# Earlier refill of the first expert weight buffers, earlier attention denominators and reordered router logits in a fused attention and MoE kernel

A Trainium2 kernel in raw Bass, reviewed for correctness before it was run.

## The reference

~~~python
import numpy as np
import jax
import jax.numpy as jnp
def _softmax(x, axis=-1):
    return jax.nn.softmax(x, axis=axis)
def _gelu(x):
    return jax.nn.gelu(x, approximate=True)
def _silu(x):
    return jax.nn.silu(x)
def _sigmoid(x):
    return jax.nn.sigmoid(x)
def _layernorm(x, axis=-1, eps=1e-05):
    m = jnp.mean(x, axis=axis, keepdims=True)
    v = jnp.var(x, axis=axis, keepdims=True)
    return (x - m) / jnp.sqrt(v + eps)
def _scatter_add(tgt, idx, src, axis=0):
    return tgt.at[idx].add(src)
def _segment_sum(src, seg, n):
    return jax.ops.segment_sum(src, seg, n)
kernel_name = 'mk_prb_d1_jaxref_r8_d4958e'
def setup_inputs(seed: int=0):
    np.random.seed(seed)
    _w = jnp.asarray
    def _L0_attn_setup():
        import jax, jax.numpy as jnp
        import numpy as np
        H = 16
        EPS_DEN = 1e-06
        def _decay_scan(x, decay, init):
            xT = jnp.moveaxis(x, 2, 0)
            def step(s, xt):
                s = decay * s + xt
                return (s, s)
            _, ys = jax.lax.scan(step, init, xT)
            return jnp.moveaxis(ys, 0, 2)
        def _phi(z):
            return jax.nn.elu(z) + 1.0
        def _reference_tuple_inner(x, w_qkv, w_out, decay_param):
            B, T, Hid = x.shape
            D = Hid // H
            qkv = x @ w_qkv
            q, k, v = jnp.split(qkv, 3, axis=-1)
            def to_bhtd(t):
                return t.reshape(B, T, H, D).transpose(0, 2, 1, 3)
            q = _phi(to_bhtd(q))
            k = _phi(to_bhtd(k))
            v = to_bhtd(v)
            decay = jax.nn.sigmoid(decay_param).reshape(1, H, 1)
            init = jnp.zeros((B, H, D), dtype=x.dtype)
            running_kv = _decay_scan(k * v, decay, init)
            running_ksum = _decay_scan(k, decay, init)
            den = jnp.clip(jnp.sum(q * running_ksum, axis=-1, keepdims=True), EPS_DEN, None)
            out = q * running_kv / den
            out = out.transpose(0, 2, 1, 3).reshape(B, T, Hid) @ w_out
            new_kv = running_kv[:, :, -1, :]
            new_ksum = running_ksum[:, :, -1, :]
            return (out, new_kv, new_ksum)
        key = jax.random.key(seed)
        k1, k2, k3 = jax.random.split(key, 3)
        x = jax.random.normal(k1, (2, 512, 256), dtype=jnp.float32)
        w_qkv = jax.random.normal(k2, (256, 768), dtype=jnp.float32) * 0.02
        w_out = jax.random.normal(k3, (256, 256), dtype=jnp.float32) * 0.02
        decay_param = jnp.full((H,), 0.95, dtype=jnp.float32)
        return {'x': x, 'w_qkv': w_qkv, 'w_out': w_out, 'decay_param': decay_param}
    _L0_attn_in = _L0_attn_setup()
    def _L0_ffn_setup():
        import jax, jax.numpy as jnp
        import numpy as np
        B, S, D, F, E, K = (2, 256, 256, 512, 8, 1)
        def _silu_mul(gu):
            g, u = jnp.split(gu, 2, axis=-1)
            return jax.nn.silu(g) * u
        def _moe_forward(hidden_states, router_w, w_gate_up, w_down, shared_gate_up, shared_down, top_k=K):
            b, s, d = hidden_states.shape
            x = hidden_states.reshape(-1, d)
            router_logits = x @ router_w.T
            topk_vals, topk_ids = jax.lax.top_k(router_logits, top_k)
            gate = jax.nn.sigmoid(topk_vals.astype(jnp.float32)).astype(x.dtype)
            xs = (x[:, None, :] * gate[:, :, None]).reshape(-1, d)
            ids_flat = topk_ids.reshape(-1)
            n_experts = w_gate_up.shape[0]
            def body(acc, inp):
                wg, wd, e = inp
                h = _silu_mul(xs @ wg)
                o = h @ wd
                mask = (ids_flat == e)[:, None]
                return (acc + jnp.where(mask, o, jnp.zeros((), o.dtype)), None)
            acc0 = jnp.zeros_like(xs)
            routed, _ = jax.lax.scan(body, acc0, (w_gate_up, w_down, jnp.arange(n_experts)))
            routed = routed.reshape(-1, top_k, d).sum(1)
            shared = _silu_mul(x @ shared_gate_up) @ shared_down
            return (routed + shared).reshape(b, s, d)
        key = jax.random.key(seed)
        ks = jax.random.split(key, 6)
        scale = 0.02
        return {'hidden_states': jax.random.normal(ks[0], (B, S, D), jnp.float32), 'router_w': jax.random.normal(ks[1], (E, D), jnp.float32) * scale, 'w_gate_up': jax.random.normal(ks[2], (E, D, 2 * F), jnp.float32) * scale, 'w_down': jax.random.normal(ks[3], (E, F, D), jnp.float32) * scale, 'shared_gate_up': jax.random.normal(ks[4], (D, 2 * F), jnp.float32) * scale, 'shared_down': jax.random.normal(ks[5], (F, D), jnp.float32) * scale}
    _L0_ffn_in = _L0_ffn_setup()
    _d = {'L0_attn_x': _L0_attn_in['x'], 'L0_attn_w_qkv': _L0_attn_in['w_qkv'], 'L0_attn_w_out': _L0_attn_in['w_out'], 'L0_attn_decay_param': _L0_attn_in['decay_param'], 'L0_ffn_router_w': _L0_ffn_in['router_w'], 'L0_ffn_w_gate_up': _L0_ffn_in['w_gate_up'], 'L0_ffn_w_down': _L0_ffn_in['w_down'], 'L0_ffn_shared_gate_up': _L0_ffn_in['shared_gate_up'], 'L0_ffn_shared_down': _L0_ffn_in['shared_down']}
    _x0 = _d['L0_attn_x']
    _d['L0_attn_x'] = jax.random.normal(jax.random.fold_in(jax.random.key(seed), 1), (1, 1024, 256), dtype=_x0.dtype)
    del _x0
    return _d
def reference(L0_attn_x, L0_attn_w_qkv, L0_attn_w_out, L0_attn_decay_param, L0_ffn_router_w, L0_ffn_w_gate_up, L0_ffn_w_down, L0_ffn_shared_gate_up, L0_ffn_shared_down):
    def _L0_attn_ref(x, w_qkv, w_out, decay_param):
        import jax, jax.numpy as jnp
        import numpy as np
        H = 16
        EPS_DEN = 1e-06
        def _decay_scan(x, decay, init):
            xT = jnp.moveaxis(x, 2, 0)
            def step(s, xt):
                s = decay * s + xt
                return (s, s)
            _, ys = jax.lax.scan(step, init, xT)
            return jnp.moveaxis(ys, 0, 2)
        def _phi(z):
            return jax.nn.elu(z) + 1.0
        def _reference_tuple_inner(x, w_qkv, w_out, decay_param):
            B, T, Hid = x.shape
            D = Hid // H
            qkv = x @ w_qkv
            q, k, v = jnp.split(qkv, 3, axis=-1)
            def to_bhtd(t):
                return t.reshape(B, T, H, D).transpose(0, 2, 1, 3)
            q = _phi(to_bhtd(q))
            k = _phi(to_bhtd(k))
            v = to_bhtd(v)
            decay = jax.nn.sigmoid(decay_param).reshape(1, H, 1)
            init = jnp.zeros((B, H, D), dtype=x.dtype)
            running_kv = _decay_scan(k * v, decay, init)
            running_ksum = _decay_scan(k, decay, init)
            den = jnp.clip(jnp.sum(q * running_ksum, axis=-1, keepdims=True), EPS_DEN, None)
            out = q * running_kv / den
            out = out.transpose(0, 2, 1, 3).reshape(B, T, Hid) @ w_out
            new_kv = running_kv[:, :, -1, :]
            new_ksum = running_ksum[:, :, -1, :]
            return (out, new_kv, new_ksum)
        return _reference_tuple_inner(x, w_qkv, w_out, decay_param)[0]
    def _L0_ffn_ref(hidden_states, router_w, w_gate_up, w_down, shared_gate_up, shared_down):
        import jax, jax.numpy as jnp
        import numpy as np
        B, S, D, F, E, K = (2, 256, 256, 512, 8, 1)
        def _silu_mul(gu):
            g, u = jnp.split(gu, 2, axis=-1)
            return jax.nn.silu(g) * u
        def _moe_forward(hidden_states, router_w, w_gate_up, w_down, shared_gate_up, shared_down, top_k=K):
            b, s, d = hidden_states.shape
            x = hidden_states.reshape(-1, d)
            router_logits = x @ router_w.T
            topk_vals, topk_ids = jax.lax.top_k(router_logits, top_k)
            gate = jax.nn.sigmoid(topk_vals.astype(jnp.float32)).astype(x.dtype)
            xs = (x[:, None, :] * gate[:, :, None]).reshape(-1, d)
            ids_flat = topk_ids.reshape(-1)
            n_experts = w_gate_up.shape[0]
            def body(acc, inp):
                wg, wd, e = inp
                h = _silu_mul(xs @ wg)
                o = h @ wd
                mask = (ids_flat == e)[:, None]
                return (acc + jnp.where(mask, o, jnp.zeros((), o.dtype)), None)
            acc0 = jnp.zeros_like(xs)
            routed, _ = jax.lax.scan(body, acc0, (w_gate_up, w_down, jnp.arange(n_experts)))
            routed = routed.reshape(-1, top_k, d).sum(1)
            shared = _silu_mul(x @ shared_gate_up) @ shared_down
            return (routed + shared).reshape(b, s, d)
        return _moe_forward(hidden_states, router_w, w_gate_up, w_down, shared_gate_up, shared_down)
    x = L0_attn_x
    xn = _layernorm(x, axis=-1)
    x = x + _L0_attn_ref(xn, L0_attn_w_qkv, L0_attn_w_out, L0_attn_decay_param) + _L0_ffn_ref(xn, L0_ffn_router_w, L0_ffn_w_gate_up, L0_ffn_w_down, L0_ffn_shared_gate_up, L0_ffn_shared_down)
    return x
_drawn_inputs = setup_inputs
def setup_inputs(seed=0):
    import zlib
    import numpy as np
    out = dict(_drawn_inputs(seed))
    spreads = {'L0_attn_decay_param': (0.949999988079071, 0.6)}
    factors = {'L0_attn_w_qkv': 23.297,
     'L0_attn_w_out': 23.071,
     'L0_ffn_router_w': 6.562,
     'L0_ffn_w_gate_up': 6.115,
     'L0_ffn_w_down': 6.098,
     'L0_ffn_shared_gate_up': 8.0,
     'L0_ffn_shared_down': 8.0}
    for name, (base, spread) in spreads.items():
        noise = np.random.default_rng([zlib.crc32(name.encode()), seed]).standard_normal(out[name].shape)
        drawn = base * np.exp(spread * noise) if base else spread * noise
        out[name] = jnp.asarray(drawn.astype(out[name].dtype))
    for name, factor in factors.items():
        out[name] = (out[name] * factor).astype(out[name].dtype)
    return out
~~~

## The kernel before

This version passed the check below.

Parts that the change does not touch are left out, as marked.

~~~python
from contextlib import ExitStack
import concourse.bass as bass
from concourse import mybir
ALU = mybir.AluOpType
ACT = mybir.ActivationFunctionType
AX = mybir.AxisListType
F32 = mybir.dt.float32
F32R = mybir.dt.float32r
BF16 = mybir.dt.bfloat16
I32 = mybir.dt.int32
P = 128
HEADS = 16
EPS_LN = 1e-5
EPS_DEN = 1e-6
SLOTS = 144
HS = SLOTS // 2
WARM = 16
def build(nc, x, w_qkv, w_out, decay_param, router_w, w_gate_up, w_down, shared_gate_up, shared_down, out):
    _, T, D = x.shape
    E, _, F2 = w_gate_up.shape
    F = F2 // 2
    NT = T // P
    KC = D // P
    FC = F // P
    NH = T // 512
    TH = NT // NH
    HC = HEADS // KC
    HD = D // HEADS
    TILES = (T + E * (SLOTS - 1)) // SLOTS
    STEPS = (T - 1) // SLOTS
    ROWS = (TILES + 2) * SLOTS
    x_rows = x.rearrange("a (i p) d -> p (a i) d", p=P)
    out_rows = out.rearrange("a (i p) d -> p (a i) d", p=P)
    sorted_rows = nc.dram_tensor("sorted_rows", (ROWS, D), F32, kind="Internal").ap()
    rden_rows = nc.dram_tensor("rden_rows", (NT * D, P), F32, kind="Internal").ap()
    with ExitStack() as ctx:
        def sb(name, shape, dt):
            return ctx.enter_context(nc.sbuf_tensor(name, shape, dt))
        def sem(name):
            return ctx.enter_context(nc.semaphore(name))
        ident = sb("ident", [P, P], F32)
        before = sb("before", [P, P], BF16)
        ones = sb("ones", [P, P], BF16)
        head_of = sb("head_of", [P, HC], F32)
        spread = sb("spread", [HEADS, KC, P], F32)
        em = sb("em", [P, E], F32)
        em_int = sb("em_int", [P, E], I32)
        steps_int = sb("steps_int", [P, E, STEPS], I32)
        steps = sb("steps", [P, E, STEPS], F32)
        restart = sb("restart", [P, E, NT], F32)
        ones8 = sb("ones8", [P, E], F32)
        ZK = 16
        ZW = ROWS * D // P // ZK
        zeros = sb("zeros", [P, ZW], F32)
        x_sb = sb("x_sb", [P, NT, D], F32)
        xn = sb("xn", [P, NT, D], F32)
        bn = sb("bn", [P, NT, 6], F32)
        mv = sb("mv", [P, NT, 2], F32)
        ve = sb("ve", [P, NT], F32)
        sd = sb("sd", [P, NT], F32)
        rs = sb("rs", [P, NT], F32)
        rt = sb("rt", [P, NT], F32)
        rstd = sb("rstd", [P, NT], F32)
        shift = sb("shift", [P, NT], F32)
        xT_hi = sb("xT_hi", [P, KC, T], F32R)
        xT_lo = sb("xT_lo", [P, KC, T], F32R)
        router = sb("router", [E, D], F32)
        rT = sb("rT", [P, KC, 2, E], F32R)
        low_logits = sb("low_logits", [P, E, NT], F32)
        logits = sb("logits", [P, E, NT], F32)
        top = sb("top", [P, NT], F32)
        is_top = sb("is_top", [P, E, NT], F32)
        cand = sb("cand", [P, E, NT], F32)
        first = sb("first", [P, NT], F32)
        chosen = sb("chosen", [P, E, NT], BF16)
        upto = sb("upto", [P, E, NT], F32)
        pos = sb("pos", [P, E, NT], F32)
        over = sb("over", [P, E, STEPS], F32)
        tiles_of = sb("tiles_of", [P, E], F32)
        tiles_one = sb("tiles_one", [P, E], F32)
        tiles_upto = sb("tiles_upto", [P, E], F32)
        base = sb("base", [P, E], F32)
        slot = sb("slot", [P, NT], F32)
        slot_row = sb("slot_row", [P, NT], I32)
        plan = sb("plan", [1, E], I32)
        gexp = sb("gexp", [P, NT], F32)
        gone = sb("gone", [P, NT], F32)
        gate = sb("gate", [P, NT], F32)
        wqkv = sb("wqkv", [P, KC, 3 * D], F32)
        wqkv_hi = sb("wqkv_hi", [P, KC, 3 * D], F32R)
        wqkv_lo = sb("wqkv_lo", [P, KC, 3 * D], F32R)
# ... lines 92 to 134 left out
        ps = ctx.enter_context(nc.psum_tensor("ps", [P, 8, 512], F32))
        ROUTE = 6
# ... lines 137 to 176 left out
        s_qkv = sem("s_qkv")
        s_er = sem("s_er")
        s_kv = sem("s_kv")
        s_q = sem("s_q")
        s_qmin = sem("s_qmin")
        s_qk = sem("s_qk")
        s_den = sem("s_den")
        s_rden = sem("s_rden")
        s_rdT = sem("s_rdT")
        s_rdTc = sem("s_rdTc")
        s_rdram = sem("s_rdram")
        s_spread = sem("s_spread")
        s_att = sem("s_att")
        s_atth = sem("s_atth")
        s_attl = sem("s_attl")
        s_shi = sem("s_shi")
        s_slo = sem("s_slo")
        s_phi = sem("s_phi")
        s_plo = sem("s_plo")
        s_sg = sem("s_sg")
        s_ss = sem("s_ss")
        s_sh = sem("s_sh")
        s_shh = sem("s_shh")
        s_shl = sem("s_shl")
        s_xg = sem("s_xg")
        s_xgT = sem("s_xgT")
        s_xgc = sem("s_xgc")
        s_gup = sem("s_gup")
        s_silu = sem("s_silu")
        s_hr = sem("s_hr")
        s_down = sem("s_down")
        s_yT = sem("s_yT")
        s_yback = sem("s_yback")
        s_yrow = sem("s_yrow")
        s_ystore = sem("s_ystore")
        s_stored = sem("s_stored")
        s_gather = sem("s_gather")
        s_acc = sem("s_acc")
        s_sum = sem("s_sum")
        s_fin = sem("s_fin")
        s_out = sem("s_out")
        s_dve = sem("s_dve")
        block = ctx.enter_context(nc.Block())
        gu_dram = w_gate_up.rearrange("e (c p) n -> e p c n", p=P)
        dn_dram = w_down.rearrange("e (c p) n -> e p c n", p=P)
        gate_bank = [4, 0, 2, 4] + [2, 0, 4, 2]
        def three(o, w_hi, w_lo, m_hi, m_lo, start, stop):
            nc.tensor.matmul(o, w_hi, m_hi, start=start, stop=False)
            nc.tensor.matmul(o, w_hi, m_lo, start=False, stop=False)
            return nc.tensor.matmul(o, w_lo, m_hi, start=False, stop=stop)
        @block.sync
        def _(sp):
            for n in range(2 * NH):
                two = slice(2 * n, 2 * n + 2)
                sp.dma_start(x_sb[:, two, :], x_rows[:, two, :]).then_inc(s_x[n], 16)
            sp.dma_start(router[:, :], router_w).then_inc(s_router, 16)
            sp.dma_start(dec_in[:, :], decay_param.rearrange("(h o) -> h o", o=1)).then_inc(s_dec, 16)
            sp.dma_start(wqkv[:, :, :], w_qkv.rearrange("(c p) n -> p c n", p=P)).then_inc(s_wqkv, 16)
            sp.wait_ge(s_wqkv, 16)
            sp.dma_start(sgu[:, :, :], shared_gate_up.rearrange("(c p) n -> p c n", p=P)).then_inc(s_sgu, 16)
            sp.wait_ge(s_const, 1)
            sp.dma_start(sorted_rows.rearrange("r d -> (r d)").rearrange("(p k w) -> p k w", p=P, k=ZK),
                         zeros[:, :].unsqueeze(1).broadcast_to([P, ZK, ZW])).then_inc(s_zero, 16)
            sp.dma_start(sdn[:, :, :], shared_down.rearrange("(c p) n -> p c n", p=P)).then_inc(s_sdn, 16)
            sp.dma_start(wout[:, :, :], w_out.rearrange("(c p) n -> p c n", p=P)).then_inc(s_wout, 16)
            for e in range(2):
                sp.dma_start(gu[e][:, :, :], gu_dram[e]).then_inc(s_gu[e], 16)
                sp.dma_start(dn[e][:, :, :], dn_dram[e]).then_inc(s_dn[e], 16)
            def refill(i, p):
                done = sp.value_load(plan[0:1, bass.ds(2 * i + p, 1)], min_val=1, max_val=TILES)
                sp.wait_ge(s_gup, 2 * done)
                sp.dma_start(gu[p][:, :, :], gu_dram[bass.ds(2 * i + (p + 2), 1)].rearrange("e p c n -> p (e c) n")).then_inc(s_gu[p], 16)
                sp.wait_ge(s_down, done)
                sp.dma_start(dn[p][:, :, :], dn_dram[bass.ds(2 * i + (p + 2), 1)].rearrange("e p c n -> p (e c) n")).then_inc(s_dn[p], 16)
            sp.wait_ge(s_rdTc, 1)
            sp.dma_start(rden_rows.rearrange("(q d) t -> q d t", d=HD), rdT[:, :].unsqueeze(1).broadcast_to([NT * HEADS, HD, P])).then_inc(s_rdram, 16)
            sp.wait_ge(s_rdram, 16)
            for c in range(KC):
                sp.dma_start(rspread[:, c, :].rearrange("p (i t) -> p i t", i=NT),
                             rden_rows.rearrange("(i c p) t -> c p i t", c=KC, p=P)[c]).then_inc(s_spread, 16)
            with sp.Fori(0, E // 2 - 1) as i:
                for p in range(2):
                    refill(i, p)
            for i in range(NT):
                sp.wait_ge(s_fin, i + 1)
                sp.dma_start(out_rows[:, i, :], x_sb[:, i, :]).then_inc(s_out, 16)
            sp.wait_ge(s_out, 16 * NT)
        @block.gpsimd
        def _(pool):
            pool.memset(zeros[:, :], 0.0).then_inc(s_const, 1)
            pool.memset(ident[:, :], 0.0).then_inc(s_const, 1)
            pool.memset(ones[:, :], 1.0).then_inc(s_const, 1)
            pool.memset(head_of[:, :], 1.0).then_inc(s_const, 1)
            pool.memset(spread[:, :, :], 1.0).then_inc(s_const, 1)
            pool.wait_ge(s_const, 5)
            pool.affine_select(out=ident[:, :], in_=ident[:, :], compare_op=ALU.not_equal, fill=1.0,
                               base=0, pattern=[[-1, P]], channel_multiplier=1).then_inc(s_const, 1)
            pool.affine_select(out=before[:, :], in_=ones[:, :], compare_op=ALU.is_gt, fill=0.0,
                               base=0, pattern=[[1, P]], channel_multiplier=-1).then_inc(s_const, 1)
            pool.affine_select(out=head_of[:, :], in_=head_of[:, :], compare_op=ALU.is_ge, fill=0.0,
                               base=0, pattern=[[-HD, HC]], channel_multiplier=1).then_inc(s_const, 1)
            pool.affine_select(out=spread[:, :, :], in_=spread[:, :, :], compare_op=ALU.is_ge, fill=0.0,
                               base=0, pattern=[[P, KC], [1, P]], channel_multiplier=-HD).then_inc(s_const, 1)
            pool.wait_ge(s_const, 9)
            pool.affine_select(out=head_of[:, :], in_=head_of[:, :], compare_op=ALU.is_ge, fill=0.0,
                               base=HD - 1, pattern=[[HD, HC]], channel_multiplier=-1).then_inc(s_const, 1)
            pool.affine_select(out=spread[:, :, :], in_=spread[:, :, :], compare_op=ALU.is_ge, fill=0.0,
                               base=HD - 1, pattern=[[-P, KC], [-1, P]], channel_multiplier=HD).then_inc(s_const, 1)
            pool.iota(em_int[:, :], pattern=[[1, E]], base=-E, channel_multiplier=0).then_inc(s_const, 1)
            pool.iota(steps_int[:, :, :], pattern=[[0, E], [SLOTS, STEPS]], base=SLOTS,
                      channel_multiplier=0).then_inc(s_const, 1)
            pool.memset(restart[:, :, :], 1.0).then_inc(s_const, 1)
            pool.memset(ones8[:, :], 1.0).then_inc(s_const, 1)
            pool.memset(yT[:, :, :], 0.0).then_inc(s_yT, 1)
            pool.memset(yrow[:, :, :], 0.0).then_inc(s_yrow, 1)
            pool.wait_ge(s_const, 15)
            pool.memset(restart[:, :, 0:1], 0.0).then_inc(s_const, 1)
            pool.tensor_copy(em[:, :], em_int[:, :]).then_inc(s_const, 1)
            pool.tensor_copy(steps[:, :, :], steps_int[:, :, :]).then_inc(s_const, 1)
            for k, j in enumerate((1, 2, 0)):
                if k == 0:
                    pool.wait_ge(s_whk, 1)
                else:
                    pool.wait_ge(s_whi, k)
                cols = slice(j * D, (j + 1) * D)
                pool.tensor_tensor(wqkv_lo[:, :, cols], wqkv[:, :, cols], wqkv_hi[:, :, cols].bitcast(F32), ALU.subtract).then_inc(s_wlo, 1)
            for k in range(4):
                pool.wait_ge(s_shi, k + 1)
                c, cols = k // 2, slice((k % 2) * F, (k % 2 + 1) * F)
                pool.tensor_tensor(sgu_lo[:, c, cols], sgu[:, c, cols], sgu_hi[:, c, cols].bitcast(F32), ALU.subtract).then_inc(s_slo, 1)
            pool.wait_ge(s_zero, 16)
            pool.wait_ge(s_yrow, 1)
            pool.dma_start(sorted_rows[0:SLOTS, :].rearrange("(j p) d -> p j d", p=HS), yrow[:, :, :]).then_inc(s_ystore, 16)
            n, c = 0, 1
            pool.wait_ge(s_er, 4)
            pool.tensor_scalar(ez[:, 1, :], ez[:, 1, :], 1.0, None, ALU.min).then_inc(s_qmin, 1)
            pool.wait_ge(s_qmin, 1)
            pool.tensor_tensor(q_sb[:, c, n * 512:(n + 1) * 512], ez[:, 1, :], rz[:, 1, :], ALU.add).then_inc(s_q, 1)
            pool.wait_ge(s_slot, 1)
            pool.wait_ge(s_ystore, 16)
            for i in range(NT):
                pool.wait_ge(s_xs, i + 1)
                pool.indirect_dma_start(sorted_rows, bass.IndirectOffsetOnAxis(ap=slot_row[:, i:i + 1], axis=0),
                                        xn[:, i, :], None).then_inc(s_scatter, 16)
            pool.wait_ge(s_scatter, 16 * NT)
            pool.wait_ge(s_slo, 4)
            pool.dma_start(xg, sorted_rows[SLOTS:2 * SLOTS, :].rearrange("(j p) d -> p j d", p=HS)).then_inc(s_xg, 16)
            pool.wait_ge(s_plan, 1)
            total = pool.value_load(plan[0:1, E - 1:E], min_val=E, max_val=TILES)
            with pool.Fori(0, total) as t:
                pool.wait_ge(s_xgT, t + 1)
                pool.dma_start(xg, sorted_rows[bass.ds(t * SLOTS + 2 * SLOTS, SLOTS), :].rearrange("(j p) d -> p j d", p=HS)).then_inc(s_xg, 16)
                pool.wait_ge(s_yrow, t + 2)
                pool.dma_start(sorted_rows[bass.ds(t * SLOTS, SLOTS), :].rearrange("(j p) d -> p j d", p=HS), yrow[:, :, :]).then_inc(s_ystore, 16)
            pool.wait_ge(s_yrow, total + 2)
# ... lines 332 to 341 left out
        def _(act):
            A = nc.scalar.activation
# ... lines 344 to 419 left out
            total = act.value_load(plan[0:1, E - 1:E], min_val=E, max_val=TILES)
            with act.Fori(0, total) as t:
                for h in range(2):
                    act.wait_ge(s_gup, 2 * t + (h + 1))
# ... lines 424 to 429 left out
        def _(dve):
# ... lines 431 to 435 left out
            V = nc.vector
# ... lines 437 to 483 left out
                link(V.tensor_tensor_scan(tiles_upto[:, :], ones8[:, :], tiles_one[:, :], 0.0, ALU.mult, ALU.add))
                link(V.tensor_tensor(base[:, :], tiles_upto[:, :], tiles_one[:, :], ALU.subtract))
                link(V.scalar_tensor_tensor(pos[:, :, :], base[:, :].unsqueeze(2).broadcast_to([P, E, NT]), float(SLOTS), pos[:, :, :], ALU.mult, ALU.add))
                link(V.tensor_tensor(pos[:, :, :], pos[:, :, :], chosen[:, :, :], ALU.mult))
                link(V.tensor_reduce(slot[:, :], pos[:, :, :].rearrange("p e i -> p i e"), AX.X, ALU.add))
                dve.wait_ge(s_gexp, 1)
                link(V.tensor_scalar(gone[:, :], gexp[:, :], 1.0, None, ALU.add))
                V.reciprocal(gate[:, :], gone[:, :])
                V.tensor_scalar(slot_row[:, :], slot[:, :], float(SLOTS), None, ALU.add).then_inc(s_slot, 1)
                V.tensor_copy(plan[:, :], tiles_upto[0:1, :]).then_inc(s_plan, 1)
            for i in range(TH):
                ins = statistics(i)
            link(ins)
            variances(0)
            normalise(0)
            dve.wait_ge(s_wqkv, 16)
            V.tensor_copy(wqkv_hi[:, :, D:2 * D], wqkv[:, :, D:2 * D]).then_inc(s_whk, 1)
            dve.wait_ge(s_rhi, 1)
            V.tensor_tensor(rT[:, :, 1, :], ps[:, 7, 0:KC * E].rearrange("p (c e) -> p c e", e=E),
                            rT[:, :, 0, :].bitcast(F32), ALU.subtract).then_inc(s_rlo, 1)
            statistics(TH)
            statistics(TH + 1)
            x_lo(0)
            statistics(TH + 2)
            link(statistics(TH + 3))
            variances(1)
            normalise(1)
            dve.wait_ge(s_dece, 1)
            link(V.tensor_scalar(dec_1[:, :], dec_e[:, :], 1.0, None, ALU.add))
            V.reciprocal(dec_h[:, :], dec_1[:, :]).then_inc(s_dech, 1)
            for a in range(2 * NH):
                n, c = a // 2, a % 2
                cols = slice(n * 512, (n + 1) * 512)
                rate = decay[:, c:c + 1].broadcast_to([P, 512])
                dve.wait_ge(s_er, 2 * a + 1)
                link(V.scalar_tensor_tensor(k_sb[:, :], ez[:, 0, :], 1.0, rz[:, 0, :], ALU.min, ALU.add))
                dve.wait_ge(s_qkv, 3 * a + 2)
                V.tensor_tensor(kv_sb[:, :], k_sb[:, :], ps[:, (3 * a + 1) % 4, :], ALU.mult).then_inc(s_kv, 1)
                if a == 0:
                    x_lo(1)
                    dve.wait_ge(s_decp, 1)
                    link(V.tensor_copy(decay[:, :], ps[:, 7, 64:64 + KC]))
                if a == 1:
                    choose()
                if a == 2:
                    place()
                V.tensor_tensor_scan(ksum[:, c, cols], rate, k_sb[:, :], ksum[:, c, n * 512 - 1:n * 512] if n else 0.0, ALU.mult, ALU.add)
                dve.wait_ge(s_kv, a + 1)
                link(V.tensor_tensor_scan(kvsum[:, c, cols], rate, kv_sb[:, :], kvsum[:, c, n * 512 - 1:n * 512] if n else 0.0, ALU.mult, ALU.add))
                if a != 1:
                    dve.wait_ge(s_er, 2 * a + 2)
                    V.scalar_tensor_tensor(q_sb[:, c, cols], ez[:, 1, :], 1.0, rz[:, 1, :], ALU.min, ALU.add).then_inc(s_q, 1)
            def times_q(sums, c, n):
                cols = slice(n * 512, (n + 1) * 512)
                return V.tensor_tensor(sums[:, c, cols], q_sb[:, c, cols], sums[:, c, cols], ALU.mult)
            def shared_hidden(n, f):
                k = n * FC + f
                if f < FC:
                    dve.wait_ge(s_ss, k + 1)
                    dve.wait_ge(s_sg, 2 * k + 2)
                    if k >= 2:
                        dve.wait_ge(s_shl, k - 1)
                    V.tensor_tensor(h_sb[:, k % 2, :], silu_sb[n][:, k % 2, :], ps[:, gate_bank[k] + 1, :], ALU.mult).then_inc(s_sh, 1)
                if f >= 1:
                    dve.wait_ge(s_shh, k)
                    V.tensor_tensor(hT_lo[n][:, f - 1, :], h_sb[:, (k - 1) % 2, :], hT_hi[n][:, f - 1, :].bitcast(F32), ALU.subtract).then_inc(s_shl, 1)
            dve.wait_ge(s_slo, 4)
            dve.wait_ge(s_q, 2 * NH)
            for c in range(KC):
                times_q(ksum, c, 0).then_inc(s_qk, 1)
            shared_hidden(0, 0)
            for c in range(KC):
                times_q(ksum, c, 1).then_inc(s_qk, 1)
            for f in range(1, FC):
                if f == FC - 1:
                    dve.wait_ge(s_den, 1)
                    link(V.tensor_scalar(den[:, :], ps[:, ROUTE, 0:NT * HEADS], EPS_DEN, None, ALU.max))
                    V.reciprocal(rden[:, :], den[:, :]).then_inc(s_rden, 1)
                shared_hidden(0, f)
                if f <= KC:
                    for n in range(NH):
                        ins = times_q(kvsum, f - 1, n)
                    link(ins)
            shared_hidden(0, FC)
            dve.wait_ge(s_phi, 2)
            V.tensor_tensor(sdn_lo, sdn[:, :, :], sdn_hi.bitcast(F32), ALU.subtract).then_inc(s_plo, 1)
            V.tensor_tensor(wout_lo, wout[:, :, :], wout_hi.bitcast(F32), ALU.subtract).then_inc(s_plo, 1)
            def rows_copy(t):
                dve.wait_ge(s_yback, t + 1)
                dve.wait_ge(s_ystore, 16 * t + 16)
                V.tensor_copy(yrow[:, :, :].rearrange("p j d -> p (j d)"), ps[0:HS, 7, :]).then_inc(s_yrow, 1)
            dve.wait_ge(s_plan, 1)
            total = dve.value_load(plan[0:1, E - 1:E], min_val=E, max_val=TILES)
            with dve.Fori(0, total) as t:
                for h in range(2):
                    dve.wait_ge(s_silu, 2 * t + (h + 1))
                    V.tensor_tensor(hr[:, 2 * h:2 * h + 2, :].rearrange("p f s -> p (f s)"), act_sb[:, h, 0:2 * SLOTS],
                                    ps[:, 2 * h + 1, 0:2 * SLOTS], ALU.mult).then_inc(s_hr, 1)
                    if h == 0:
                        rows_copy(t)
            rows_copy(total)
            dve.wait_ge(s_spread, 16 * KC)
            for c in range(KC):
                V.tensor_tensor(kvsum[:, c, :], kvsum[:, c, :], rspread[:, c, :], ALU.mult).then_inc(s_att, 1)
            for f in range(FC + 1):
                shared_hidden(1, f)
                if f < KC:
                    dve.wait_ge(s_atth, f + 1)
                    V.tensor_tensor(att_lo[:, f, :], kvsum[:, f, :], att_hi[:, f, :].bitcast(F32), ALU.subtract).then_inc(s_attl, 1)
            for i in range(TH):
                dve.wait_ge(s_acc, i + 1)
                V.tensor_tensor(x_sb[:, i, :], x_sb[:, i, :], ps[:, 4 + i, 0:D], ALU.add).then_inc(s_sum, 1)
            dve.wait_ge(s_gather, 16 * NT)
            for i in range(NT):
                if i < TH:
                    dve.wait_ge(s_sum, i + 1)
                V.tensor_tensor(x_sb[:, i, :], x_sb[:, i, :], y_tok[:, i, :], ALU.add).then_inc(s_fin if i < TH else s_sum, 1)
            for i in range(TH, NT):
                dve.wait_ge(s_acc, i + 1)
                dve.wait_ge(s_sum, i + 1)
                V.tensor_tensor(x_sb[:, i, :], x_sb[:, i, :], ps[:, 4 + i % TH, 0:D], ALU.add).then_inc(s_fin, 1)
        @block.tensor
        def _(pe):
            mm = nc.tensor.matmul
            tr = nc.tensor.transpose
            def transpose_tokens(n):
                for j in range(TH):
                    i = n * TH + j
                    if j < 2:
                        pe.wait_ge(s_xn, 2 * n + j + 1)
                    else:
                        pe.wait_ge(s_xna, 2 * n + j - 1)
                    if n and j == 0:
                        pe.wait_ge(s_xlo, 2)
                    for c in range(KC):
                        ins = tr(ps[:, 4 + c, j * P:(j + 1) * P], xn[:, i, c * P:(c + 1) * P], ident[:, :])
                    ins.then_inc(s_xT, 1)
            def router_logits(n):
                pe.wait_ge(s_rlo, 1)
                pe.wait_ge(s_xlo, 2 * n + 2)
                for i in range(n * TH, (n + 1) * TH):
                    cols = slice(i * P, (i + 1) * P)
                    both = ps[:, ROUTE, i * 2 * E:(i + 1) * 2 * E]
                    mm(both, xT_hi[:, 0, cols], rT[:, 0, :, :].rearrange("p h e -> p (h e)"), start=True, stop=False)
                    for c in range(KC):
                        mm(both[:, 0:E], xT_lo[:, c, cols], rT[:, c, 0, :], start=False, stop=False, skip_group_check=True)
                    ins = mm(both, xT_hi[:, 1, cols], rT[:, 1, :, :].rearrange("p h e -> p (h e)"), start=False, stop=True)
                if n:
                    ins.then_inc(s_logit, 1)
            def ranks():
                pe.wait_ge(s_chosen, 1)
                pick = chosen[:, :, :].rearrange("p e i -> p (e i)")
                mm(rank_ps, before[:, :], pick, start=True, stop=True)
# ... lines 637 to 657 left out
                        if t == 0:
                            pe.wait_ge(s_xhi, kc + 1)
                        mm(o, wqkv_hi[:, kc, cols], xT_hi[:, kc, rows], start=(kc == 0), stop=False)
                def hi_lo(last):
                    for kc in range(KC):
                        if t == 0:
                            pe.wait_ge(s_xlo, kc + 1)
                        ins = mm(o, wqkv_hi[:, kc, cols], xT_lo[:, kc, rows], start=False, stop=last and kc == KC - 1)
                    return ins
                def lo_hi(last):
                    if t < 3:
                        pe.wait_ge(s_wlo, t + 1)
                    for kc in range(KC):
                        ins = mm(o, wqkv_lo[:, kc, cols], xT_hi[:, kc, rows], start=False, stop=last and kc == KC - 1)
                    return ins
                hi_hi()
                if t == 0:
                    lo_hi(False)
                    ins = hi_lo(True)
                else:
                    hi_lo(False)
                    ins = lo_hi(True)
                ins.then_inc(s_qkv, 1)
            def shared_tile(n, f, u, total=None):
                k = n * FC + f
                if k == 0:
                    pe.wait_ge(s_slo, 3 + u)
                if k == 1 and u == 0:
                    pe.wait_ge(s_er, 4 * NH - 1)
                if k == 2 and u == 0:
                    pe.wait_ge(s_er, 4 * NH)
                    pe.wait_ge(s_kv, 2 * NH)
                if f == 3:
                    pe.wait_ge((s_ss, s_sh)[u], k - 2)
                if k == 6 and u == 0:
                    pe.wait_ge(s_xgc, total + 1)
                    pe.wait_ge(s_yT, total + 1)
                for kc in range(KC):
                    col = u * F + f * P
                    ins = three(ps[:, gate_bank[k] + u, :], sgu_hi[:, kc, col:col + P], sgu_lo[:, kc, col:col + P],
                                xT_hi[:, kc, n * 512:(n + 1) * 512], xT_lo[:, kc, n * 512:(n + 1) * 512], kc == 0, kc == KC - 1)
                ins.then_inc(s_sg, 1)
            def denominators(tiles):
                pe.wait_ge(s_qk, KC * (max(tiles) // TH + 1))
                for i in tiles:
                    for c in range(KC):
                        col = i * HEADS + c * HC
                        ins = mm(ps[:, ROUTE, col:col + HC], ksum[:, c, i * P:(i + 1) * P], head_of[:, :], start=True, stop=True)
                return ins
            def transpose_sorted(loaded):
                pe.wait_ge(s_xg, loaded)
                for c in range(KC):
                    for j in range(2):
                        col = c * SLOTS + j * HS
                        ins = tr(ps[:, 4, col:col + HS], xg[:, j, c * P:(c + 1) * P], ident[0:HS, 0:HS])
                ins.then_inc(s_xgT, 1)
            def transpose_back(copied):
                pe.wait_ge(s_yT, copied)
                for c in range(KC):
                    for j in range(2):
                        ins = tr(ps[0:HS, 7, j * D + c * P:j * D + (c + 1) * P], yT[:, c, j * HS:(j + 1) * HS], ident[:, :])
                ins.then_inc(s_yback, 1)
            pe.wait_ge(s_const, 3)
            with pe.Fori(0, WARM) as _i:
                mm(ps[:, 0, :], ones[:, :], ones[:, :].unsqueeze(1).broadcast_to([P, 4, P]), start=True, stop=True)
            pe.wait_ge(s_const, 11)
            pe.wait_ge(s_router, 16)
            for c in range(KC):
                ins = tr(ps[:, 7, c * E:(c + 1) * E], router[:, c * P:(c + 1) * P], ident[0:E, 0:E])
            ins.then_inc(s_rT, 1)
            transpose_tokens(0)
            for t in range(4):
                qkv_tile(t)
            transpose_tokens(1)
            pe.wait_ge(s_dech, 1)
            for c in range(KC):
                ins = mm(ps[:, 7, 64 + c:65 + c], spread[:, c, :], dec_h[:, :], start=True, stop=True)
            ins.then_inc(s_decp, 1)
            router_logits(0)
            for t in range(4, 6):
                qkv_tile(t)
            router_logits(1)
            for t in range(6, 9):
                qkv_tile(t)
            ranks()
            for t in range(9, 12):
                qkv_tile(t)
            ends = []
            def read_end():
                e = len(ends)
                ends.append(pe.value_load(plan[0:1, e:e + 1], min_val=e + 1, max_val=TILES))
            for f in range(FC):
                for u in range(2):
                    shared_tile(0, f, u)
                    if f == 0 and u == 0:
                        pe.wait_ge(s_plan, 1)
                    read_end()
                    if (f, u) == (2, 1):
                        denominators(range(3))
                    if (f, u) == (3, 0):
                        denominators(range(3, NT)).then_inc(s_den, 1)
            pe.wait_ge(s_ss, FC)
            transpose_sorted(16)
            pe.wait_ge(s_rden, 1)
            tr(ps[:, 7, 0:P], rden[:, :], ident[:, :]).then_inc(s_rdT, 1)
            pe.wait_ge(s_sh, FC - 1)
            for e in range(E):
                p = e % 2
                pe.wait_ge(s_gu[p], 16 * (e // 2) + 16)
                with pe.Fori(ends[e - 1] if e else 0, ends[e]) as t:
                    pe.wait_ge(s_xgc, t + 1)
                    for h in range(2):
                        for u in range(2):
                            for f in (2 * h, 2 * h + 1):
                                for kc in range(KC):
                                    col = u * F + f * P
                                    ins = mm(ps[:, 2 * h + u, (f % 2) * SLOTS:(f % 2 + 1) * SLOTS],
                                             gu[p][:, kc, col:col + P], xgT[:, kc, :], start=(kc == 0), stop=(kc == KC - 1))
                        ins.then_inc(s_gup, 1)
                        if h == 0:
                            if e == 0:
                                pe.wait_ge(s_rdTc, 1)
                            pe.wait_ge(s_yrow, t + 1)
                            transpose_back(t + 1)
                    transpose_sorted(16 * t + 32)
                    if e == 0:
                        pe.wait_ge(s_sh, FC)
                    pe.wait_ge(s_dn[p], 16 * (e // 2) + 16)
                    for h in range(2):
                        pe.wait_ge(s_hr, 2 * t + (h + 1))
                        for c in range(KC):
                            for f in (2 * h, 2 * h + 1):
                                ins = mm(ps[:, 5 + c, 0:SLOTS], dn[p][:, f, c * P:(c + 1) * P], hr[:, f, :],
                                         start=(f == 0), stop=(f == FC - 1))
                    ins.then_inc(s_down, 1)
            total = ends[E - 1]
            pe.wait_ge(s_yrow, total + 1)
            shared_tile(1, 0, 0)
            transpose_back(total + 1)
            shared_tile(1, 0, 1)
            for f in range(1, FC):
                for u in range(2):
                    shared_tile(1, f, u, total)
            def finish(n):
                for i in range(n * TH, (n + 1) * TH):
                    j = i % TH
                    if n:
                        pe.wait_ge(s_sum, i - TH + 1)
                    rows = slice(j * P, (j + 1) * P)
                    o = ps[:, 4 + j, 0:D]
                    for f in range(FC):
                        three(o, hT_hi[n][:, f, rows], hT_lo[n][:, f, rows], sdn_hi[:, f, :], sdn_lo[:, f, :], f == 0, False)
                    rows = slice(i * P, (i + 1) * P)
# ... lines 811 to 822 left out
_INS = ['L0_attn_x', 'L0_attn_w_qkv', 'L0_attn_w_out', 'L0_attn_decay_param', 'L0_ffn_router_w', 'L0_ffn_w_gate_up',
        'L0_ffn_w_down', 'L0_ffn_shared_gate_up', 'L0_ffn_shared_down']
_OUTS = [((1, 1024, 256), 'float32')]
def kernel(**inputs):
    import numpy as _np
    import concourse.bacc as _bacc
    from concourse import mybir as _mybir
    from concourse.bass_utils import run_bass_kernel_spmd as _run
    nc = _bacc.Bacc("TRN2", target_bir_lowering=False, num_devices=1)
    arrays, args = {}, []
    for name in _INS:
        a = _np.ascontiguousarray(inputs[name])
        arrays[f"in_{name}_dram"] = a
        args.append(nc.dram_tensor(f"in_{name}_dram", a.shape, _mybir.dt.from_np(a.dtype), kind="ExternalInput").ap())
    for i, (shape, dtype) in enumerate(_OUTS):
        dt = _mybir.dt.from_np(_np.dtype(dtype))
        args.append(nc.dram_tensor(f"out_{i}_dram", shape, dt, kind="ExternalOutput").ap())
# ... lines 840 to 843 left out
~~~

## The change

The version shortens the waits around the expert loop. The sync engine issues the first pair of expert weight refills ahead of the reciprocal-denominator round trip through DRAM, and the dynamic loop then starts at 1. The vector engine computes the denominators ahead of the two `times_q(kvsum, f - 1, n)` products of `f == KC` instead of behind them, the tensor engine runs the first half of the router logits before the decay broadcast, and the warm-up loop drops from 16 to 14 matmuls.

~~~diff
--- before.py
+++ after.py
@@ -13,9 +13,9 @@
 EPS_LN = 1e-5
 EPS_DEN = 1e-6
 SLOTS = 144
 HS = SLOTS // 2
-WARM = 16
+WARM = 14
 def build(nc, x, w_qkv, w_out, decay_param, router_w, w_gate_up, w_down, shared_gate_up, shared_down, out):
     _, T, D = x.shape
     E, _, F2 = w_gate_up.shape
     F = F2 // 2
@@ -247,15 +247,17 @@
                 sp.wait_ge(s_gup, 2 * done)
                 sp.dma_start(gu[p][:, :, :], gu_dram[bass.ds(2 * i + (p + 2), 1)].rearrange("e p c n -> p (e c) n")).then_inc(s_gu[p], 16)
                 sp.wait_ge(s_down, done)
                 sp.dma_start(dn[p][:, :, :], dn_dram[bass.ds(2 * i + (p + 2), 1)].rearrange("e p c n -> p (e c) n")).then_inc(s_dn[p], 16)
+            for p in range(2):
+                refill(0, p)
             sp.wait_ge(s_rdTc, 1)
             sp.dma_start(rden_rows.rearrange("(q d) t -> q d t", d=HD), rdT[:, :].unsqueeze(1).broadcast_to([NT * HEADS, HD, P])).then_inc(s_rdram, 16)
             sp.wait_ge(s_rdram, 16)
             for c in range(KC):
                 sp.dma_start(rspread[:, c, :].rearrange("p (i t) -> p i t", i=NT),
                              rden_rows.rearrange("(i c p) t -> c p i t", c=KC, p=P)[c]).then_inc(s_spread, 16)
-            with sp.Fori(0, E // 2 - 1) as i:
+            with sp.Fori(1, E // 2 - 1) as i:
                 for p in range(2):
                     refill(i, p)
             for i in range(NT):
                 sp.wait_ge(s_fin, i + 1)
@@ -554,13 +556,13 @@
             shared_hidden(0, 0)
             for c in range(KC):
                 times_q(ksum, c, 1).then_inc(s_qk, 1)
             for f in range(1, FC):
-                if f == FC - 1:
+                shared_hidden(0, f)
+                if f == KC:
                     dve.wait_ge(s_den, 1)
                     link(V.tensor_scalar(den[:, :], ps[:, ROUTE, 0:NT * HEADS], EPS_DEN, None, ALU.max))
                     V.reciprocal(rden[:, :], den[:, :]).then_inc(s_rden, 1)
-                shared_hidden(0, f)
                 if f <= KC:
                     for n in range(NH):
                         ins = times_q(kvsum, f - 1, n)
                     link(ins)
@@ -728,13 +730,13 @@
             transpose_tokens(0)
             for t in range(4):
                 qkv_tile(t)
             transpose_tokens(1)
+            router_logits(0)
             pe.wait_ge(s_dech, 1)
             for c in range(KC):
                 ins = mm(ps[:, 7, 64 + c:65 + c], spread[:, c, :], dec_h[:, :], start=True, stop=True)
             ins.then_inc(s_decp, 1)
-            router_logits(0)
             for t in range(4, 6):
                 qkv_tile(t)
             router_logits(1)
             for t in range(6, 9):
~~~

## The check

The check is the build for the chip, then a run in the instruction-level simulator with its race detector on. The run must end, and the outputs must be finite and agree with the reference within bounds. The ways it can end:

A. it passes
B. a data race: two accesses to the same memory (SBUF, PSUM or DRAM) that nothing orders, a PSUM bank conflict among them
C. a semaphore race: a wait that different increments can meet, or an increment or clear that is not ordered with a wait and can change what the wait sees
D. deadlock or hang: instructions wait on each other for ever, whether the build finds the cycle, the simulator stops, or the run times out
E. NaN or inf turns up in an output or on the way
F. wrong values: finite, but they differ from the reference by more than the check allows
G. a read of memory that was never written or still holds another tile's data, or an access out of bounds
H. the build refuses the kernel: no space, an operand or instruction that the hardware rules do not allow, or a check of the builder such as low-precision accumulation
I. the chip stops the program with an error

## The review, before the run

**`plan` on the sync queue (least trusted).** `refill` opens with `done = sp.value_load(plan[0:1, bass.ds(2 * i + p, 1)], min_val=1, max_val=TILES)`. The only writer of `plan` is the vector engine in `place()`: `V.tensor_copy(plan[:, :], tiles_upto[0:1, :]).then_inc(s_plan, 1)`.

The tensor, GpSimd and vector queues each show a wait on `s_plan` before their first load of it. The sync block, shown whole, has none.

Before the change the order was indirect. SP passed `sp.wait_ge(s_rdTc, 1)` first. That count follows `s_rdT`, which PE raises after `pe.wait_ge(s_plan, 1)`, so the plan was complete.

Now `refill(0, 0)` runs ahead of `s_rdTc`. SP's only earlier waits are `s_wqkv >= 16`, its own load, and `s_const >= 1`, the first GpSimd memset. Neither follows from `place()`.

In time the two accesses are far apart, in the wrong order. SP reaches the load once the weights are in and its 15 DMAs are issued. `place()` runs at `a == 2`, after `choose()`, both router halves and the rank matmuls. SP therefore reads `plan[0]`, and the vector engine writes it later with nothing ordering the pair.

The value read is fill, not a count in 1..15. `sp.wait_ge(s_gup, 2 * done)` then has a meaningless target. If the run went on, it could hang there, or overwrite `gu[0]` too soon. The unordered read and write exist whatever the value is. A report of an unwritten read or of a value outside `max_val` could come first.

**Refill counts.** With a correct plan the split is sound. Iteration 0 is peeled and `sp.Fori(1, E // 2 - 1)` gives i = 1, 2, so experts 2..7 are each loaded once. `s_gu[p]` and `s_dn[p]` reach 64, as PE waits for with `16 * (e // 2) + 16`.

**Moving the rden store behind two refills.** Experts 0 and 1 need `s_rdTc` but never `s_rdram` or `s_spread`. The vector engine waits for `s_spread` only after `rows_copy(total)`. There is no cycle. `rdT` and `rspread` have no shown earlier reuse.

**Denominators at `f == KC` (2).** The vector engine waits on `s_den` after `shared_hidden(0, 2)`. PE raises it after `shared_tile(0, 3, 0)`, which waits `s_ss >= 1`, and after `s_qk >= 4`. All four `times_q(ksum, ...)` are issued before this loop, and `s_ss >= 3` has already been seen by `shared_hidden(0, 2)`. PE's next tile needs `s_sh >= 1`, already given. No deadlock.

Bank 6 is read only after the last denominator matmul, and the shared tiles there use banks 0 to 5. `link` still stands between `den` and its reciprocal.

**Router logits moved up.** `router_logits(0)` waits for `s_rlo` and `s_xlo >= 2`. The vector engine supplies both before it waits on `s_dece`, and `qkv_tile(0)` already needed the same `s_xlo`. It writes bank 6.

The decay matmul writes bank 7 columns 64 and 65, now after PE has passed `s_rlo`, so the vector read of the router transpose there has finished. The vector wait on `s_decp` only comes later; no cycle.

**Rest.** `WARM = 14` changes only discarded products in bank 0. Shapes, dtypes and arithmetic are unchanged. The static `bass.ds(2 * 0 + (p + 2), 1)` is in range for eight experts.

The doubt is only how the plan read is reported. As the access pair is unordered and the race detector is on, a data race on `plan` is the likeliest first report.

Chances: A 3%, B 60%, C 2%, D 9%, E 2%, F 2%, G 16%, H 1%, I 5%.

Forecast: B

## The result

The version read memory that it had not written, or went out of bounds.

~~~text
RuntimeError: Attempt to read data for sbuf tensor plan (id: 48) accessed memory that's uninitialized
~~~

## The repair

A later version passed the same check. Against the failing version:

~~~diff
--- before.py
+++ after.py
@@ -242,18 +242,19 @@
             for e in range(2):
                 sp.dma_start(gu[e][:, :, :], gu_dram[e]).then_inc(s_gu[e], 16)
                 sp.dma_start(dn[e][:, :, :], dn_dram[e]).then_inc(s_dn[e], 16)
             def refill(i, p):
                 done = sp.value_load(plan[0:1, bass.ds(2 * i + p, 1)], min_val=1, max_val=TILES)
                 sp.wait_ge(s_gup, 2 * done)
                 sp.dma_start(gu[p][:, :, :], gu_dram[bass.ds(2 * i + (p + 2), 1)].rearrange("e p c n -> p (e c) n")).then_inc(s_gu[p], 16)
                 sp.wait_ge(s_down, done)
                 sp.dma_start(dn[p][:, :, :], dn_dram[bass.ds(2 * i + (p + 2), 1)].rearrange("e p c n -> p (e c) n")).then_inc(s_dn[p], 16)
+            sp.wait_ge(s_plan, 1)
             for p in range(2):
                 refill(0, p)
             sp.wait_ge(s_rdTc, 1)
             sp.dma_start(rden_rows.rearrange("(q d) t -> q d t", d=HD), rdT[:, :].unsqueeze(1).broadcast_to([NT * HEADS, HD, P])).then_inc(s_rdram, 16)
             sp.wait_ge(s_rdram, 16)
             for c in range(KC):
                 sp.dma_start(rspread[:, c, :].rearrange("p (i t) -> p i t", i=NT),
                              rden_rows.rearrange("(i c p) t -> c p i t", c=KC, p=P)[c]).then_inc(s_spread, 16)
             with sp.Fori(1, E // 2 - 1) as i:
~~~

## Why

**The fault.** The change puts two peeled calls ahead of the denominator round trip in the sync queue:

`for p in range(2):` / `refill(0, p)` / `sp.wait_ge(s_rdTc, 1)`

The first thing `refill` does is load from SBUF: `done = sp.value_load(plan[0:1, bass.ds(2 * i + p, 1)], min_val=1, max_val=TILES)`. `plan` is allocated by `plan = sb("plan", [1, E], I32)`. Its only shown writer is `V.tensor_copy(plan[:, :], tiles_upto[0:1, :]).then_inc(s_plan, 1)`, inside `place()`.

**Order of events.** Before its first `refill`, the sync queue waits only for `s_wqkv >= 16`, the weight load it issued itself, and `s_const >= 1`, the first GpSimd memset. Its other work up to that point is issuing loads and the zero fill.

The vector engine reaches `place()` only at `if a == 2:` in the attention loop. By then it has done the statistics, both normalisations and `choose()`. The sync queue therefore reads `plan[0]` while no byte of `plan` has been written. The message fits that: `Attempt to read data for sbuf tensor plan (id: 48) accessed memory that's uninitialized`. It names neither engine nor column. The repair, which touches only the sync queue, settles the engine, and `refill(0, 0)` is the first load of `plan` in that queue.

**Why the earlier version was safe.** There the first `refill` came after `sp.wait_ge(s_rdTc, 1)`. PE waits for `s_plan` during the first shared tiles and raises `s_rdT` after them. `s_rdTc` counts the copy of that transpose; the increment stands in lines left out. The plan was thus complete by way of a wait placed there for another buffer, `rdT`. Moving `refill` above that line removed the only order the sync queue had with the plan.

**The repair.** It adds one line, `sp.wait_ge(s_plan, 1)`, before the peeled calls. Among the lines shown, `s_plan` is raised once, by the copy that writes `plan`, and that one instruction writes all `E` columns. A count of 1 therefore means the whole plan is there. The later `refill` calls in `sp.Fori(1, E // 2 - 1)` follow in the same queue and need no wait of their own.

This cures the fault and does not merely silence the check: `done` now holds a real tile count, so `sp.wait_ge(s_gup, 2 * done)` guards `gu[p]` as meant. The wait closes no cycle, since the loads shown that lead to the plan are issued before it, and the repaired version passed.

**Lines with no part in it.** `WARM = 14`, the denominators at `f == KC`, the earlier `router_logits(0)` and the loop start of 1 all stand unchanged in the version that passed.

**Not settled.** The run stopped at the read, so it does not show whether the race detector would also have reported the pair. Nor does it show what a simulator that let the read through would have done with the value (not run).

## On a chip

Yes, by the code, though no chip run is shown: the load would take whatever bytes lay in `plan`. A large value could leave `sp.wait_ge(s_gup, 2 * done)` waiting for ever, and a small one could let expert 2's weights replace expert 0's in `gu[0]` before they are used. The Trainium skill's architecture overview supports the missing order: each engine runs its own instruction stream, and streams synchronise only through semaphores.

## The review in hindsight

The review named the cause and the exact missing wait, but chose another letter: B at 60%, with G at 16%. What decided the cause was comparing the queues that load `plan` and finding that the sync block has no `s_plan` wait, then tracing the old order through `s_rdTc`.

The step that went wrong is "As the access pair is unordered and the race detector is on, a data race on `plan` is the likeliest first report." It assumed that the pair would be reported before the read itself was refused.

The review's own trace pointed the other way. It had "SP therefore reads `plan[0]`, and the vector engine writes it later" and "The value read is fill". `plan` has one writer and no memset among the lines shown, and that writer runs at `a == 2`, long after the sync queue has issued its loads. The read thus meets bytes that nothing had written, and it happens before the second access of the pair exists. Following that order to its end would have put G first.

The remarks on the refill counts, the denominators and the router logits agree with the repaired run, which keeps those changes.

## What to carry to other kernels

When an instruction moves above a wait in its own queue, list every buffer it reads or writes and check which of them that wait was ordering, even if the wait names another buffer. If other engines wait on a semaphore before reading a shared value, each engine that reads it needs that wait or something else that orders it after the write, such as a chain that leads to that wait. To foresee the report, place the read and the first write in time: here a read that came before the only shown write was reported as uninitialised memory, not as a race.
